# A change to a kernel

A Trainium2 kernel in Tile for eight cores. Each change is traced through the code before it is run; then its result is given, and at the end why.

## The inputs

From the reference program:

~~~python
kernel_name = 'mk_perceiver_d1_seqx_r4_427319'
~~~

The reference program's inputs, by name, type and shape, before any split over the cores:

~~~text
x: bfloat16 [16, 64, 256]
ctx_1024: bfloat16 [16, 1601, 256]
L0_xattn_Wq: bfloat16 [256, 1024]
L0_xattn_Wkv: bfloat16 [256, 2048]
L0_xattn_Wo: bfloat16 [1024, 256]
L0_xattn_ln_g: bfloat16 [256]
L0_xattn_ln_b: bfloat16 [256]
L0_attn_q_heads: bfloat16 [256, 256]
L0_attn_k_heads: bfloat16 [256, 256]
L0_attn_v_heads: bfloat16 [256, 256]
L0_attn_output_proj: bfloat16 [256, 256]
L0_ffn_Wgate: bfloat16 [256, 8]
L0_ffn_bgate: bfloat16 [8]
L0_ffn_W1: bfloat16 [8, 256, 512]
L0_ffn_b1: bfloat16 [8, 512]
L0_ffn_W2: bfloat16 [8, 256, 512]
L0_ffn_b2: bfloat16 [8, 512]
L0_ffn_Wg: bfloat16 [8, 512, 512]
L0_ffn_bg: bfloat16 [8, 512]
L0_ffn_Wl: bfloat16 [8, 512, 512]
L0_ffn_bl: bfloat16 [8, 512]
L0_ffn_W3: bfloat16 [8, 512, 256]
L0_ffn_b3: bfloat16 [8, 256]
~~~

## The kernel

This version passes the check below.

~~~python
import concourse.bass as bass
from contextlib import contextmanager
import concourse.tile as tile
from concourse import mybir
FP32 = mybir.dt.float32
BF16 = mybir.dt.bfloat16
I32 = mybir.dt.int32
ALU = mybir.AluOpType
ACTF = mybir.ActivationFunctionType
RANKS = [list(range(8))]
ALL = ("core_a", "core_b", "hbm")
def input_shard_spec():
    e3 = (ALL, None, None)
    e2 = (ALL, None)
    return {
        "x": e3,
        "ctx_1024": e3,
        "L0_ffn_W1": e3,
        "L0_ffn_W2": e3,
        "L0_ffn_Wg": e3,
        "L0_ffn_Wl": e3,
        "L0_ffn_W3": e3,
        "L0_ffn_b1": e2,
        "L0_ffn_b2": e2,
        "L0_ffn_bg": e2,
        "L0_ffn_bl": e2,
        "L0_ffn_b3": e2,
    }
def kernel(tc, ins, outs):
    nc = tc.nc
    out = outs[0]
    LOOK = 2
    DEN = 1e30
    NK, NT, TAIL, TPAD, EPS = 1601, 13, 65, 80, 1e-5
    with (
        tc.sbuf_pool(name="const", bufs=1) as cp,
        tc.sbuf_pool(name="big", bufs=1) as bp,
        tc.sbuf_pool(name="work", bufs=2) as wp,
        tc.sbuf_pool(name="att", bufs=5) as ap_,
        tc.psum_pool(name="ps_s", bufs=3) as pss,
        tc.psum_pool(name="ps_acc", bufs=1) as psa,
        tc.psum_pool(name="ps_t", bufs=3) as pst,
    ):
        def ps(name):
            return pss.tile([128, 512], FP32, name=name, tag="s")
        def pt(name, dt=FP32):
            return pst.tile([128, 512 if dt == FP32 else 1024], dt, name=name, tag="t")
        zz = cp.tile([128, 512], BF16, name="zz")
        onesc = cp.tile([128, 1], BF16, name="onesc")
        tiny = cp.tile([1, 8], FP32, name="tiny")
        nc.vector.memset(tiny[:], 0.0)
        nc.scalar.activation(tiny[:, 4:8], tiny[:, 0:4], ACTF.Exp)
        nc.vector.memset(zz[:], 0.0)
        xf = cp.tile([128, 256], BF16, name="xf")
        wkv = bp.tile([128, 2, 2048], BF16, name="wkv")
        wq = bp.tile([128, 2, 1024], BF16, name="wq")
        gb = cp.tile([128, 2, 2], BF16, name="gb")
        wkv_d = ins["L0_xattn_Wkv"].rearrange("(h p) n -> p h n", p=128)
        wq_d = ins["L0_xattn_Wq"].rearrange("(h p) n -> p h n", p=128)
        ctx_sb = [bp.tile([128, NT, 256], BF16, name=f"ctx{b}") for b in range(2)]
        xh = [bp.tile([128, NT, 256], BF16, name=f"xh{b}") for b in range(2)]
        xhT = [bp.tile([128, NT, 2, 128], BF16, name=f"xhT{b}") for b in range(2)]
        ctx_d = [ins["ctx_1024"][b, 0:1536, :].rearrange("(p k) d -> p k d", p=128) for b in range(2)]
        def ctx_load(eng, b, k0, k1):
            if k0 < 12:
                eng.dma_start(out=ctx_sb[b][:, k0:min(k1, 12), :], in_=ctx_d[b][:, k0:min(k1, 12), :])
            if k1 == NT:
                eng.dma_start(out=ctx_sb[b][0:TAIL, 12, :], in_=ins["ctx_1024"][b, 1536:NK, :])
        wo = bp.tile([128, 8, 256], BF16, name="wo")
        WA = ("q_heads", "k_heads", "v_heads", "output_proj")
        wa = bp.tile([128, 4, 2, 256], BF16, name="wa")
        waA = bp.tile([128, 4, 2, 2, 128], BF16, name="waA")
        w1 = bp.tile([128, 2, 512], BF16, name="w1")
        w2 = bp.tile([128, 2, 512], BF16, name="w2")
        wg = bp.tile([128, 4, 512], BF16, name="wg")
        wl = bp.tile([128, 4, 512], BF16, name="wl")
        w3 = bp.tile([128, 4, 256], BF16, name="w3")
        fb = cp.tile([128, 4, 4], BF16, name="fb")
        wg9 = cp.tile([128, 2, 9], BF16, name="wg9")
        bg9 = cp.tile([128, 9], BF16, name="bg9")
        b3 = cp.tile([1, 2, 256], BF16, name="b3")
        with tc.manual_schedule(engines={mybir.EngineType.SP}):
            nc.sync.dma_start(out=xf[:], in_=ins["x"].rearrange("b s d -> (b s) d"))
            nc.sync.dma_start(out=wkv[:, :, 0:512], in_=wkv_d[:, :, 0:512])
            ctx_load(nc.sync, 0, 0, 2)
            nc.sync.dma_start(out=wq[:, :, 0:512], in_=wq_d[:, :, 0:512])
            ctx_load(nc.sync, 0, 2, 4)
            nc.sync.dma_start(out=wkv[:, :, 512:1024], in_=wkv_d[:, :, 512:1024])
            nc.sync.dma_start(out=wq[:, :, 512:1024], in_=wq_d[:, :, 512:1024])
            ctx_load(nc.sync, 0, 4, 8)
            nc.sync.dma_start(out=gb[:, 1, :], in_=ins["L0_xattn_ln_b"].rearrange("(h p) -> p h", p=128))
            ctx_load(nc.sync, 0, 8, 13)
            nc.sync.dma_start(out=wkv[:, :, 1024:2048], in_=wkv_d[:, :, 1024:2048])
            ctx_load(nc.sync, 1, 0, 6)
            ctx_load(nc.sync, 1, 6, 13)
            nc.sync.dma_start(out=wo[:], in_=ins["L0_xattn_Wo"].rearrange("(t p) n -> p t n", p=128))
        nc.scalar.dma_start(out=gb[:, 0, :], in_=ins["L0_xattn_ln_g"].rearrange("(h p) -> p h", p=128))
        ident = cp.tile([128, 128], BF16, name="ident")
        mm = cp.tile([128, 2, 256], BF16, name="mm")
        tk = cp.tile([128, 2, 256], BF16, name="tk")
        tv = cp.tile([128, 2, 256], BF16, name="tv")
        cmask = cp.tile([128, 64], BF16, name="cmask")
        cmask8 = cp.tile([128, 8, 64], BF16, name="cmask8")
        keep = cp.tile([128, 8, 64], BF16, name="keep")
        hmask = cp.tile([128, 8, 64], BF16, name="hmask")
        cst = [cp.tile([128, NT, 6], FP32, name=f"cst{b}") for b in range(2)]
        cmv = [cp.tile([128, NT, 2], FP32, name=f"cmv{b}") for b in range(2)]
        crs = [cp.tile([128, NT], FP32, name=f"crs{b}") for b in range(2)]
        gbf = cp.tile([128, 2], FP32, name="gbf")
        mhalf = cp.tile([128, 8], FP32, name="mhalf")
        def warm(n):
            wt = ps("warm")
            for _ in range(n):
                nc.tensor.matmul(wt[:], lhsT=zz[:, 0:128], rhs=zz[:], start=True, stop=True)
        warm(6)
        def rsqrt_ops(dst, var, p, n, tag):
            v = wp.tile([128, n], FP32, name="rv" + tag)
            if tag == "l":
                V = nc.vector
                y = wp.tile([128, n], FP32, name="ry" + tag)
                t = wp.tile([128, n], FP32, name="rt" + tag)
                u = wp.tile([128, n], FP32, name="ru" + tag)
                V.tensor_scalar(out=v[p], in0=var, scalar1=EPS, scalar2=None, op0=ALU.add)
                V.tensor_scalar(out=y[p].bitcast(I32), in0=v[p].bitcast(I32), scalar1=-0.5, scalar2=float(0x5F3759DF), op0=ALU.mult, op1=ALU.add)
                V.scalar_tensor_tensor(out=t[p], in0=y[p], scalar=y[p], in1=v[p], op0=ALU.mult, op1=ALU.mult)
                V.tensor_scalar(out=u[p], in0=t[p], scalar1=0.375, scalar2=-1.25, op0=ALU.mult, op1=ALU.add)
                V.tensor_tensor(out=u[p], in0=u[p], in1=t[p], op=ALU.mult)
                yield V.scalar_tensor_tensor(out=dst, in0=u[p], scalar=1.875, in1=y[p], op0=ALU.add, op1=ALU.mult)
                return
            yield nc.gpsimd.tensor_scalar(out=v[p], in0=var, scalar1=EPS, scalar2=None, op0=ALU.add)
            yield nc.gpsimd.tensor_tensor(out=dst, in0=v[p], in1=mhalf[p, 0:n], op=ALU.pow)
        def layernorm(dst, src, p, tag):
            st = wp.tile([128, 6], FP32, name="st" + tag)
            mv = wp.tile([128, 2], FP32, name="mv" + tag)
            rs = wp.tile([128, 1], FP32, name="rs" + tag)
            nc.vector.bn_stats(st[p], src)
            nc.vector.bn_aggr(mv[p], st[p])
            for _ in rsqrt_ops(rs[p], mv[p, 1:2], p, 1, "l"):
                pass
            nc.vector.tensor_scalar(out=dst, in0=src, scalar1=mv[p, 0:1], scalar2=rs[p], op0=ALU.subtract, op1=ALU.mult)
        def transposes(dst, src, p, nblk, eng):
            n = p.stop - p.start
            t_ = pt("ptr", BF16)
            for i in range(nblk):
                nc.tensor.transpose(t_[:, i * n:(i + 1) * n], src[:, i * 128:(i + 1) * 128], ident[p, p])
            eng(dst, t_[:, 0:nblk * n].rearrange("p (i n) -> p i n", i=nblk))
        def transposes2(dst, src, r, eng):
            t_ = pt("ptr", BF16)
            for i in range(2):
                nc.tensor.transpose(t_[:, i * 128:(i + 1) * 128], src[:, i * 128:(i + 1) * 128], ident[:])
            eng(dst, t_[:, 0:256].rearrange("p (i n) -> p i n", i=2)[:, :, r])
        full = slice(0, 128)
        xn = cp.tile([128, 256], BF16, name="xn")
        xnT = cp.tile([128, 2, 128], BF16, name="xnT")
        qT = cp.tile([128, 2, 8, 64], BF16, name="qT")
        wkT = cp.tile([128, 8, 256], BF16, name="wkT")
        QT = bp.tile([128, 2, 2, 16, 64], BF16, name="QT")
        def wkT_part(j):
            pw = pt("pw")
            for t in range(2):
                for hd in range(2):
                    nc.tensor.matmul(pw[:, t * 256:(t + 1) * 256], lhsT=wkv[:, hd, (2 * j + t) * 128:(2 * j + t + 1) * 128],
                                     rhs=tk[:, hd, :], start=(hd == 0), stop=(hd == 1))
            nc.scalar.copy(wkT[:, 2 * j:2 * j + 2, :], pw[:].rearrange("p (t n) -> p t n", t=2))
        def q_part(b, g, eng=None):
            pq = pt("pq")
            for t in range(4):
                for hd in range(2):
                    nc.tensor.matmul(pq[:, t * 64:(t + 1) * 64], lhsT=wq[:, hd, (4 * g + t) * 128:(4 * g + t + 1) * 128],
                                     rhs=xnT[:, hd, 64 * b:64 * b + 64], start=(hd == 0), stop=(hd == 1))
            dst, src = qT[:, b, 4 * g:4 * g + 4, :], pq[:, 0:256].rearrange("p (t n) -> p t n", t=4)
            if eng:
                eng.tensor_scalar(out=dst, in0=src, scalar1=0.125, scalar2=None, op0=ALU.mult)
            else:
                nc.scalar.activation(dst, src, ACTF.Copy, scale=0.125)
        def q_both():
            pq = pt("pq")
            for t in range(4):
                for hd in range(2):
                    nc.tensor.matmul(pq[:, t * 128:(t + 1) * 128], lhsT=wq[:, hd, (4 + t) * 128:(5 + t) * 128],
                                     rhs=xnT[:, hd, :], start=(hd == 0), stop=(hd == 1))
            for b in range(2):
                nc.scalar.activation(qT[:, b, 4:8, :], pq[:].rearrange("p (t c n) -> p c t n", t=4, c=2)[:, b], ACTF.Copy, scale=0.125)
        def Q_both(par, half):
            pQ = pt("pQ")
            o = 64 * par
            for i in range(4):
                nc.tensor.matmul(pQ[:, i * 128:(i + 1) * 128], lhsT=wkT[o:o + 64, 4 + i, half * 128:half * 128 + 128],
                                 rhs=qT[o:o + 64, :, 4 + i, :], start=True, stop=True)
            for b in range(2):
                dst = QT[:, half, b, 8:16, :].rearrange("p (t two) q -> p two t q", two=2)[:, par]
                nc.scalar.copy(dst, pQ[:].rearrange("p (t c q) -> p c t q", t=4, c=2)[:, b])
        def Q_part(b, g, odd=None):
            for par in range(2):
                pQ = ps("pQ")
                o = 64 * par
                for half in range(2):
                    for i in range(4):
                        nc.tensor.matmul(pQ[:, half * 256 + i * 64:half * 256 + (i + 1) * 64],
                                         lhsT=wkT[o:o + 64, 4 * g + i, half * 128:half * 128 + 128],
                                         rhs=qT[o:o + 64, b, 4 * g + i, :], start=True, stop=True)
                dst = QT[:, :, b, 8 * g:8 * g + 8, :].rearrange("p f (t two) q -> p f two t q", two=2)[:, :, par]
                (odd if odd and par else nc.scalar.copy)(dst, pQ[:].rearrange("p (f t q) -> p f t q", f=2, t=4))
        def stats_ops(b, k0, k1):
            for k in range(k0, k1):
                np_ = 128 if k < 12 else TAIL
                yield nc.vector.bn_stats(cst[b][0:np_, k, :], ctx_sb[b][0:np_, k, :])
            for k in range(k0, k1):
                np_ = 128 if k < 12 else TAIL
                yield nc.vector.bn_aggr(cmv[b][0:np_, k, :], cst[b][0:np_, k, :])
        def chain_ops(b, k0, k1):
            return rsqrt_ops(crs[b][:, k0:k1], cmv[b][:, k0:k1, 1], full, k1 - k0, f"c{k1 - k0}")
        def apply(b, k0, k1):
            for k in range(k0, k1):
                np_ = 128 if k < 12 else TAIL
                nc.vector.tensor_scalar(out=xh[b][0:np_, k, 0:255], in0=ctx_sb[b][0:np_, k, 0:255],
                                        scalar1=cmv[b][0:np_, k, 0:1], scalar2=crs[b][0:np_, k:k + 1],
                                        op0=ALU.subtract, op1=ALU.mult)
        def pe_T(b, k0, k1):
            t_ = pt("ptx", BF16)
            for k in range(k0, k1):
                np_ = 128 if k < 12 else TPAD
                for hd in range(2):
                    c = ((k - k0) * 2 + hd) * 128
                    nc.tensor.transpose(t_[:, c:c + np_], xh[b][0:np_, k, hd * 128:(hd + 1) * 128], ident[0:np_, 0:np_])
            def copy():
                kf = min(k1, 12)
                last = nc.vector.tensor_copy(xhT[b][:, k0:kf, :, :].rearrange("p k h r -> p (k h r)"), t_[:, 0:(kf - k0) * 256])
                if k1 == NT:
                    last = nc.vector.tensor_copy(xhT[b][:, 12, :, 0:TPAD], t_[:, (12 - k0) * 256:(13 - k0) * 256].rearrange("p (h r) -> p h r", h=2)[:, :, 0:TPAD])
                return last
            return copy
        def dma_T(b, k0, k1):
            kf = min(k1, 12)
            nc.sync.dma_start_transpose(
                out=xhT[b][:, k0:kf, :, :].rearrange("p k h r -> p (k h) r"),
                in_=xh[b][:, k0:kf, :].rearrange("p k d -> p (k d)"))
            if k1 == NT:
                nc.sync.dma_start_transpose(out=xhT[b][:, 12, :, 0:TPAD], in_=xh[b][0:TPAD, 12, :])
        done = object()
        def run(*gens):
            gens = list(gens)
            while gens:
                for g in list(gens):
                    if next(g, done) is done:
                        gens.remove(g)
        otms = [cp.tile([128, 4, 64], BF16, name=f"otm{g}") for g in range(2)]
        outT = bp.tile([128, 8, 128], BF16, name="outT")
        UNITS = [(0, 0), (0, 1), (1, 0), (1, 1)]
        OTs = {}
        rcs = cp.tile([128, 32], FP32, name="rcs")
        STEPS = [(u, kt) for u in range(4) for kt in range(NT)]
        ENGS = (mybir.EngineType.PE, mybir.EngineType.Activation, mybir.EngineType.DVE, mybir.EngineType.Pool, mybir.EngineType.SP)
        ats, accs = {}, {}
        bad = cp.tile([1, 1], I32, name="bad")
        def rows(kt):
            return 128 if kt < 12 else TAIL
        def x_scores(i):
            u, kt = STEPS[i]
            b, hh = UNITS[u]
            sp = ps("sp")
            for half in range(2):
                nc.tensor.matmul(sp[0:rows(kt), :], lhsT=xhT[b][:, kt, half, 0:rows(kt)],
                                 rhs=QT[:, half, b, hh * 8:hh * 8 + 8, :].rearrange("p h q -> p (h q)"), start=(half == 0), stop=(half == 1))
            return sp
        def x_exp(i, at):
            m = rows(STEPS[i][1])
            nc.scalar.activation(at[0:m, :], x_scores(i)[0:m, :], ACTF.Exp)
        def x_acc():
            return [psa.tile([128, 512], FP32, name=f"acc{i_}", tag=f"acc{i_}") for i_ in range(2)]
        def x_pv(i, at, acc):
            u, kt = STEPS[i]
            m = rows(kt)
            for half in range(2):
                nc.tensor.matmul(acc[half][:], lhsT=xh[UNITS[u][0]][0:m, kt, half * 128:(half + 1) * 128], rhs=at[0:m, :],
                                 start=(kt == 0), stop=(kt == NT - 1))
        def x_out(acc, OT):
            nc.vector.tensor_copy(OT[0][:], acc[0][:])
            nc.scalar.copy(OT[1][:], acc[1][:])
        def x_max():
            for u in range(4):
                b, hh = UNITS[u]
                mx = wp.tile([128, 512], FP32, name="mx")
                for kt in range(NT):
                    m = rows(kt)
                    sp = x_scores(u * NT + kt)
                    if kt == 0:
                        nc.vector.tensor_copy(mx[:], sp[:])
                    else:
                        nc.vector.tensor_tensor(out=mx[0:m, :], in0=mx[0:m, :], in1=sp[0:m, :], op=ALU.max)
                mrow = wp.tile([1, 512], FP32, name="mrow")
                nc.gpsimd.tensor_reduce(out=mrow[:], in_=mx[:], axis=mybir.AxisListType.C, op=ALU.max)
                nrow = wp.tile([1, 512], BF16, name="nrow")
                nc.vector.tensor_scalar(out=nrow[:], in0=mrow[:], scalar1=-1.0, scalar2=None, op0=ALU.mult)
                nc.gpsimd.dma_start(out=QT[127:128, 1, b, hh * 8:hh * 8 + 8, :].rearrange("p h q -> p (h q)"), in_=nrow[:])
        def main_x(safe=False):
            ops = []
            for i in range(len(STEPS) + LOOK):
                if i < len(STEPS):
                    ops.append((0, i))
                ops.append((1, i - LOOK) if i >= LOOK else None)
            ops = [o for o in ops if o]
            for n in reversed(range(len(ops) - 1)):
                if ops[n][0] == 1 and ops[n][1] > 0 and STEPS[ops[n][1]][1] == 0:
                    ops[n], ops[n + 1] = ops[n + 1], ops[n]
            for kind, i in ops:
                u, kt = STEPS[i]
                if kind == 0:
                    ats[i] = ap_.tile([128, 512], BF16, name="at")
                    x_exp(i, ats[i])
                else:
                    if kt == 0:
                        accs[u] = x_acc()
                    x_pv(i, ats[i], accs[u])
                    if kt == NT - 1:
                        OTs[u] = [wp.tile([128, 512], BF16, name=f"OT{i_}") for i_ in range(2)]
                        x_out(accs[u], OTs[u])
                        start(evac_tail(u, safe), 3)
                yield
        bg = []
        defer = []
        def start(gen, wait=0):
            bg.append([gen, wait])
        def tick():
            for t in list(bg):
                t[1] -= 1
                if t[1] <= 0:
                    w = next(t[0], done)
                    if w is done:
                        bg.remove(t)
                    else:
                        t[1] = w
        def later(n, f):
            defer.append(f if n == 1 else lambda: later(n - 1, f))
        def drive(main, n=None):
            while n is None or n > 0:
                late_ops = defer[:]
                defer.clear()
                fin_ = next(main, done) is done
                if not fin_:
                    tick()
                for f in late_ops:
                    f()
                if fin_:
                    return
                if n is not None:
                    n -= 1
        def flush():
            while bg:
                tick()
        def po_mm(u, g, OT):
            b, hh = UNITS[u]
            r = slice(64 * b, 64 * b + 64)
            po = pt("po")
            for i in range(4):
                h = hh * 8 + g * 4 + i
                for half in range(2):
                    nc.tensor.matmul(po[r, i * 65:(i + 1) * 65], lhsT=OT[half][:, (g * 4 + i) * 64:(g * 4 + i + 1) * 64],
                                     rhs=wv2[:, half, h, :], start=(half == 0), stop=(half == 1))
            po3 = po[r, 0:260].rearrange("p (h e) -> p h e", e=65)
            rc = rcs[:, hh * 8 + g * 4:hh * 8 + g * 4 + 4]
            nc.vector.reciprocal(rc[r].unsqueeze(2), po3[:, :, 64:65])
            otm = otms[g]
            nc.vector.tensor_tensor(out=otm[r], in0=po3[:, :, 0:64], in1=rc[r].unsqueeze(2).to_broadcast([64, 4, 64]), op=ALU.mult)
            return otm
        def po_T(u, g, otm):
            b, hh = UNITS[u]
            r = slice(64 * b, 64 * b + 64)
            t0 = hh * 4 + g * 2
            transposes2(outT[:, t0:t0 + 2, r], otm[:].rearrange("p h e -> p (h e)"), r, nc.vector.tensor_copy)
        def evac_tail(u, safe):
            b, hh = UNITS[u]
            r = slice(64 * b, 64 * b + 64)
            m0 = po_mm(u, 0, OTs[u])
            m1 = po_mm(u, 1, OTs[u])
            if hh == 1:
                py = pt("py")
                for t in range(4):
                    nc.tensor.matmul(py[:, 0:256], lhsT=outT[:, t, :], rhs=wo[:, t, :], start=(t == 0), stop=False)
            yield 3
            po_T(u, 0, m0)
            po_T(u, 1, m1)
            yield 2 - b
            if hh == 1:
                yield from tail(b, py, safe)
        wv2 = bp.tile([128, 2, 16, 65], BF16, name="wv2")
        def wv2_pv(jt, n):
            pv = pt("pv")
            for hd in range(2):
                nc.tensor.matmul(pv[:], lhsT=tv[:, hd, jt * 128:(jt + 1) * 128],
                                 rhs=wkv[:, hd, 1024 + n * 512:1024 + (n + 1) * 512], start=(hd == 0), stop=(hd == 1))
            nc.scalar.copy(wv2[:, jt, 8 * n:8 * n + 8, 0:64], pv[:].rearrange("p (h e) -> p h e", e=64))
        CH = [(0, 1), (1, 2), (2, 3), (3, 4), (4, 6), (6, 8), (8, 10), (10, 13)]
        with tc.manual_schedule(engines={mybir.EngineType.Pool, mybir.EngineType.DVE, mybir.EngineType.PE, mybir.EngineType.Activation}):
            nc.gpsimd.memset(mhalf[:], -0.5)
            nc.gpsimd.memset(ident[:], 1.0)
            nc.gpsimd.affine_select(out=ident[:], in_=ident[:], compare_op=ALU.is_equal, fill=0.0,
                                    base=0, pattern=[[-1, 128]], channel_multiplier=1)
            nc.gpsimd.memset(mm[:, 1, 0:128], 0.0)
            nc.vector.memset(mm[:, 0, 128:256], 0.0)
            nc.vector.tensor_copy(mm[:, 0, 0:128], ident[:])
            nc.vector.tensor_copy(mm[:, 1, 128:256], ident[:])
            nc.gpsimd.affine_select(out=mm[:, 1, :], in_=mm[:, 1, :], compare_op=ALU.not_equal, fill=-1.0,
                                    base=-127, pattern=[[0, 256]], channel_multiplier=1)
            nc.vector.memset(mm[:, :, 255:256], 0.0)
            nc.scalar.copy(gbf[:], gb[:, 0, :])
            for hd in range(2):
                nc.scalar.activation(tk[:, hd, :], mm[:, hd, :], ACTF.Copy, scale=gbf[:, hd:hd + 1])
            for b in range(2):
                nc.gpsimd.memset(xh[b][64:96, 12, :], 0.0)
                nc.gpsimd.memset(xh[b][:, :, 255:256], 1.0)
                nc.gpsimd.memset(cmv[b][:, 12, :], 1.0)
            layernorm(xn[:], xf[:], full, "x")
            wkT_part(0)
            run(stats_ops(0, *CH[0]))
            run(chain_ops(0, *CH[0]))
            transposes(xnT[:], xn[:], full, 2, nc.vector.tensor_copy)
            wkT_part(1)
            st1 = stats_ops(0, *CH[1])
            next(st1)
            q_part(0, 0, nc.vector)
            warm(1)
            run(st1)
            run(chain_ops(0, *CH[1]))
            apply(0, *CH[0])
            Q_part(0, 0)
            pend = pe_T(0, *CH[0])
            wkT_part(2)
            q_both()
            main = main_x()
            def prep0():
                nc.gpsimd.tensor_copy(tv[:], tk[:])
                nc.gpsimd.tensor_copy(tv[:, :, 255:256], gb[:, 1, :].unsqueeze(2))
                nc.gpsimd.memset(wv2[:, :, :, 64:65], 0.0)
                nc.gpsimd.affine_select(out=wv2[:, 1, :, 64:65], in_=wv2[:, 1, :, 64:65], compare_op=ALU.not_equal, fill=1.0,
                                        base=-127, pattern=[[0, 16], [0, 1]], channel_multiplier=1)
                for half in range(2):
                    for par in range(2):
                        Q_both(par, half)
                    yield 3
                for n in range(2):
                    for jt in range(2):
                        wv2_pv(jt, n)
                        yield 2
            def slots(c):
                return sum(2 if k >= LOOK else 1 for k in range(*c))
            for i, c in enumerate(CH):
                if i == 0:
                    continue
                if i + 1 < len(CH):
                    run(stats_ops(0, *CH[i + 1]))
                    run(chain_ops(0, *CH[i + 1]))
                pend()
                apply(0, *c)
                if i == 5:
                    start(prep0(), 4)
                n = slots(CH[i - 1])
                if i == 3:
                    wkT_part(3)
                first = 0 if i < 4 else n // 2
                drive(main, first)
                pend = pe_T(0, *c)
                drive(main, n - first)
            pend()
            for i, nm in enumerate(WA):
                nc.sync.dma_start(out=wa[:, i], in_=ins["L0_attn_" + nm].rearrange("(h p) n -> p h n", p=128))
            for t_, nm in ((w1, "W1"), (w2, "W2"), (wg, "Wg"), (wl, "Wl"), (w3, "W3")):
                nc.sync.dma_start(out=t_[:], in_=ins["L0_ffn_" + nm][0].rearrange("(h p) n -> p h n", p=128))
            waT = {nm: waA[:, i] for i, nm in enumerate(WA)}
            fbf = cp.tile([128, 4, 4], FP32, name="fbf")
            hbg = cp.tile([128, 4], FP32, name="hbg")
            ones1 = cp.tile([1, 128], BF16, name="ones1")
            def ln1():
                for c in ((0, 6), (6, 13)):
                    for k in range(*c):
                        np_ = 128 if k < 12 else TAIL
                        nc.vector.bn_stats(cst[1][0:np_, k, :], ctx_sb[1][0:np_, k, :])
                        nc.vector.bn_aggr(cmv[1][0:np_, k, :], cst[1][0:np_, k, :])
                        yield 1
                    run(chain_ops(1, *c))
                    yield 4
                    for k in range(c[0], c[1]):
                        apply(1, k, k + 1)
                        if k % 2:
                            yield 1
                    dma_T(1, *c)
                nc.sync.dma_start_transpose(out=waA[:].rearrange("p m o i r -> p (m o i) r"), in_=wa[:].rearrange("p m o n -> p (m o n)"))
            def prep1():
                nc.gpsimd.memset(onesc[:], 1.0)
                q_part(1, 0)
                yield 2
                Q_part(1, 0)
                yield 2
                nc.gpsimd.memset(cmask[:], 0.0)
                for b in range(2):
                    r = slice(64 * b, 64 * b + 64)
                    nc.gpsimd.affine_select(out=cmask[r, :], in_=cmask[r, :], compare_op=ALU.is_ge, fill=-30000.0,
                                            base=0, pattern=[[1, 64]], channel_multiplier=-1)
                nc.gpsimd.tensor_copy(cmask8[:], cmask[:].unsqueeze(1).to_broadcast([128, 8, 64]))
                nc.gpsimd.memset(keep[:], 1.0)
                for b in range(2):
                    r = slice(64 * b, 64 * b + 64)
                    nc.gpsimd.affine_select(out=keep[r], in_=keep[r], compare_op=ALU.is_ge, fill=0.0,
                                            base=0, pattern=[[0, 8], [1, 64]], channel_multiplier=-1)
                nc.gpsimd.memset(hmask[:], 1.0)
                nc.gpsimd.affine_select(out=hmask[:], in_=hmask[:], compare_op=ALU.is_ge, fill=0.0,
                                        base=0, pattern=[[-16, 8], [0, 64]], channel_multiplier=1)
                nc.gpsimd.affine_select(out=hmask[:], in_=hmask[:], compare_op=ALU.is_ge, fill=0.0,
                                        base=15, pattern=[[16, 8], [0, 64]], channel_multiplier=-1)
                for i, nm in enumerate(("b1", "b2", "bg", "bl")):
                    nc.gpsimd.dma_start(out=fb[:, i, :], in_=ins["L0_ffn_" + nm][0].rearrange("(h p) -> p h", p=128))
                nc.gpsimd.dma_start(out=wg9[:, :, 0:8], in_=ins["L0_ffn_Wgate"].rearrange("(h p) n -> p h n", p=128))
                nc.gpsimd.dma_start(out=bg9[:, 0:8], in_=ins["L0_ffn_bgate"].rearrange("(o e) -> o e", o=1).to_broadcast([128, 8]))
                nc.gpsimd.dma_start(out=b3[:], in_=ins["L0_ffn_b3"][0:1, :].unsqueeze(1).to_broadcast([1, 2, 256]))
                pid = nc.gpsimd.partition_id()
                nc.gpsimd.dma_start(out=wg9[:, :, 8:9], in_=ins["L0_ffn_Wgate"][:, bass.ds(pid, 1)].rearrange("(h p) n -> p h n", p=128))
                nc.gpsimd.dma_start(out=bg9[:, 8:9], in_=ins["L0_ffn_bgate"][bass.ds(pid, 1)].rearrange("(o e) -> o e", o=1).to_broadcast([128, 1]))
                nc.gpsimd.memset(ones1[:], 2.0)
                nc.gpsimd.tensor_copy(fbf[:], fb[:])
                nc.gpsimd.tensor_scalar(out=hbg[:], in0=fbf[:, 2, :], scalar1=0.5, scalar2=None, op0=ALU.mult)
            x1 = cp.tile([128, 256], FP32, name="x1")
            x2 = cp.tile([128, 256], FP32, name="x2")
            xn1 = cp.tile([128, 256], BF16, name="xn1")
            xn2 = cp.tile([128, 256], BF16, name="xn2")
            va = cp.tile([128, 16, 17], BF16, name="va")
            nc.gpsimd.memset(va[:, :, 16:17], 1.0)
            sa = cp.tile([128, 16, 64], BF16, name="sa")
            rca = rcs[:, 16:32]
            oa = cp.tile([128, 16, 16], BF16, name="oa")
            XW = [128, 132]
            xn2T = [cp.tile([128, XW[b]], BF16, name=f"xn2T{b}") for b in range(2)]
            xall = [bp.tile([128, 8, XW[b]], BF16, name=f"xall{b}") for b in range(2)]
            nc.gpsimd.memset(xn2T[1][:, 128:132], 0.0)
            xn1T = cp.tile([128, 2, 128], BF16, name="xn1T")
            qk = cp.tile([128, 4, 128], BF16, name="qk")
            oaT = cp.tile([128, 2, 128], BF16, name="oaT")
            for t_ in (xn1, xn2, oa, xn1T, qk, oaT, outT, otms[0], otms[1]):
                nc.gpsimd.memset(t_[:], 0.0)
            okt = cp.tile([128, 64], FP32, name="okt")
            def tail(b, py, safe):
                r = slice(64 * b, 64 * b + 64)
                for t in range(4, 8):
                    nc.tensor.matmul(py[:, 0:256], lhsT=outT[:, t, :], rhs=wo[:, t, :], start=False, stop=(t == 7))
                nc.vector.tensor_tensor(out=x1[r], in0=py[r, 0:256], in1=xf[r], op=ALU.add)
                layernorm(xn1[r], x1[r], r, "a")
                yield 6 - b
                transposes2(xn1T[:, :, r], xn1[:], r, nc.vector.tensor_copy)
                yield 1
                pqk = pt("pqk")
                for i, nm in enumerate(("q_heads", "k_heads")):
                    for oh in range(2):
                        c = (i * 2 + oh) * 64
                        for ih in range(2):
                            nc.tensor.matmul(pqk[:, c:c + 64], lhsT=waT[nm][:, oh, ih, :],
                                             rhs=xn1T[:, ih, r], start=(ih == 0), stop=(ih == 1))
                nc.vector.tensor_copy(qk[:, 0:2, r], pqk[:, 0:128].rearrange("p (c n) -> p c n", n=64))
                nc.scalar.copy(qk[:, 2:4, r], pqk[:, 128:256].rearrange("p (c n) -> p c n", n=64))
                qbs = []
                for oh in range(2):
                    qb = wp.tile([128, 8, 64], BF16, name="qb")
                    nc.vector.tensor_tensor(out=qb[:], in0=qk[:, oh, r].unsqueeze(1).to_broadcast([128, 8, 64]), in1=hmask[:], op=ALU.mult)
                    qbs.append(qb)
                pvv = pt("pvv")
                for ih in range(2):
                    nc.tensor.matmul(pvv[:, 0:256], lhsT=xn1T[:, ih, :], rhs=waT["v_heads"][:, :, ih, :], start=(ih == 0), stop=(ih == 1))
                nc.scalar.copy(va[r, :, 0:16], pvv[r, 0:256].rearrange("p (h d) -> p h d", d=16))
                yield 2
                for oh in range(2):
                    def scores(last=True):
                        psc = pt("psc")
                        if safe:
                            nc.tensor.matmul(psc[:], lhsT=ident[:], rhs=cmask8[:].rearrange("p h q -> p (h q)"), start=True, stop=False)
                        nc.tensor.matmul(psc[:], lhsT=qk[:, 2 + oh, :], rhs=qbs[oh][:].rearrange("p h q -> p (h q)"), start=not safe, stop=last)
                        return psc
                    if safe:
                        sc = wp.tile([128, 512], FP32, name="mx")
                        nc.vector.memset(sc[:], -1e30)
                        nc.vector.tensor_copy(sc[r], scores()[r, :])
                        mrow = wp.tile([1, 512], FP32, name="mrow")
                        nc.gpsimd.tensor_reduce(out=mrow[:], in_=sc[:], axis=mybir.AxisListType.C, op=ALU.max)
                        nrow = wp.tile([1, 512], BF16, name="nrow")
                        nc.vector.tensor_scalar(out=nrow[:], in0=mrow[:], scalar1=-0.5, scalar2=None, op0=ALU.mult)
                        psc = scores(False)
                        nc.tensor.matmul(psc[:], lhsT=ones1[:], rhs=nrow[:], start=False, stop=True)
                    else:
                        psc = scores()
                    nc.scalar.activation(sa[r, oh * 8:oh * 8 + 8, :], psc[r, :].rearrange("p (h q) -> p h q", q=64), ACTF.Exp, scale=0.25)
                    if not safe:
                        nc.vector.tensor_tensor(out=sa[r, oh * 8:oh * 8 + 8, :], in0=sa[r, oh * 8:oh * 8 + 8, :], in1=keep[r], op=ALU.mult)
                yield 2
                pav = pt("pav")
                for h in range(16):
                    nc.tensor.matmul(pav[r, h * 17:(h + 1) * 17], lhsT=sa[r, h, :], rhs=va[r, h, :], start=True, stop=True)
                    if h == 7 and b:
                        yield 1
                pav3 = pav[r, 0:272].rearrange("p (h d) -> p h d", d=17)
                nc.vector.reciprocal(rca[r].unsqueeze(2), pav3[:, :, 16:17])
                nc.vector.tensor_tensor(out=oa[r], in0=pav3[:, :, 0:16], in1=rca[r].unsqueeze(2).to_broadcast([64, 16, 16]), op=ALU.mult)
                yield 2
                transposes2(oaT[:, :, r], oa[:].rearrange("p h d -> p (h d)"), r, nc.vector.tensor_copy)
                nc.gpsimd.tensor_scalar(out=okt[r, 0:32], in0=rcs[r], scalar1=1.0 / DEN, scalar2=None, op0=ALU.is_ge)
                nc.gpsimd.tensor_scalar(out=okt[r, 32:64], in0=rcs[r], scalar1=DEN, scalar2=None, op0=ALU.is_le)
                for w in (32, 16, 8, 4, 2, 1):
                    nc.gpsimd.tensor_tensor(out=xn2T[1][r, 128:129] if w == 1 else okt[r, 0:w], in0=okt[r, 0:w], in1=okt[r, w:2 * w], op=ALU.mult)
                yield 1
                pp = pt("pp")
                for ih in range(2):
                    nc.tensor.matmul(pp[:, 0:256], lhsT=oaT[:, ih, :], rhs=waT["output_proj"][:, :, ih, :], start=(ih == 0), stop=(ih == 1))
                nc.vector.tensor_tensor(out=x2[r], in0=pp[r, 0:256], in1=x1[r], op=ALU.add)
                layernorm(xn2[r], x2[r], r, "f")
                yield 6 - b
                transposes2(xn2T[b][:, 0:128].rearrange("p (h f) -> p h f", h=2), xn2[:], r, nc.scalar.copy)
                with tc.collective(replica_groups=RANKS, shared_outs=[xall[b][:]], sems=1) as cc:
                    (recv,) = cc.sems
                    inc = cc.remote_dma_broadcast_einops(xall[b][:], xn2T[b][:], remote_sem=recv, repeat="R p f -> S p R f")
                    cc.wait_inc(recv, inc, acquire=[xall[b][:]])
                yield 1
            wown = [cp.tile([128, 4], FP32, name=f"wown{b}") for b in range(2)]
            ysend = [bp.tile([128, 4, 256], BF16, name=f"ysend{b}") for b in range(2)]
            red = cp.tile([128, 256], BF16, name="red")
            fin = cp.tile([128, 256], BF16, name="fin")
            oall = bp.tile([128, 8, 256], BF16, name="oall")
            outv = out.rearrange("(r b) s d -> b s r d", b=2)
            redo = None
            def gather(b, cc, recv):
                r = slice(64 * b, 64 * b + 64)
                nc.vector.tensor_tensor(out=fin[r], in0=red[r], in1=x2[r], op=ALU.add)
                inc = cc.remote_dma_broadcast_einops(oall[r], fin[r], remote_sem=recv, repeat="R p f -> S p R f")
                cc.wait_inc(recv, inc, acquire=[oall[r]])
            def store(b):
                nc.sync.dma_start(out=outv[b], in_=oall[64 * b:64 * b + 64])
            def xcols(b, ih):
                return xall[b][:, :, ih * 64:ih * 64 + 64].rearrange("p s (i j) -> p i s j", j=16)
            def gate(b):
                xcc = wp.tile([128, 2, 4, 128], BF16, name="xcc")
                for ih in range(2):
                    nc.gpsimd.tensor_copy(xcc[:, ih].rearrange("p i (s j) -> p i s j", j=16), xcols(b, ih))
                yield 8 if b else 10
                pg = pt("pg")
                for i in range(4):
                    for ih in range(2):
                        nc.tensor.matmul(pg[:, i * 9:(i + 1) * 9], lhsT=xcc[:, ih, i, :], rhs=wg9[:, ih, :], start=(ih == 0), stop=(ih == 1))
                if b == 1:
                    nc.tensor.matmul(pg[0:1, 64:72], lhsT=onesc[:], rhs=xall[1][:, :, 128], start=True, stop=True)
                gt = wp.tile([128, 4, 9], FP32, name="gt")
                nc.vector.tensor_tensor(out=gt[:], in0=pg[:, 0:36].rearrange("p (i e) -> p i e", e=9),
                                        in1=bg9[:].unsqueeze(1).to_broadcast([128, 4, 9]), op=ALU.add)
                if b == 1:
                    okc = cp.tile([1, 1], FP32, name="okc")
                    nc.vector.tensor_reduce(out=okc[:], in_=pg[0:1, 64:72], axis=mybir.AxisListType.X, op=ALU.min)
                    nc.vector.tensor_scalar(out=bad[:], in0=okc[:], scalar1=127.5, scalar2=None, op0=ALU.is_lt)
                g8 = wp.tile([128, 4, 8], FP32, name="g8")
                for i in range(4):
                    nc.vector.max(g8[:, i, :], gt[:, i, 0:8])
                dd = wp.tile([128, 2, 4], FP32, name="dd")
                nc.gpsimd.tensor_tensor(out=dd[:, 0, :], in0=gt[:, :, 8], in1=g8[:, :, 0], op=ALU.subtract)
                nc.gpsimd.tensor_tensor(out=dd[:, 1, :], in0=g8[:, :, 1], in1=g8[:, :, 0], op=ALU.subtract)
                yield 4
                ge = wp.tile([128, 2, 4], FP32, name="ge")
                nc.scalar.activation(ge[:], dd[:], ACTF.Exp)
                sel = wp.tile([128, 4], FP32, name="sel")
                nc.vector.tensor_tensor(out=sel[:], in0=gt[:, :, 8], in1=g8[:, :, 1], op=ALU.is_ge)
                nc.gpsimd.tensor_tensor(out=sel[:], in0=sel[:], in1=ge[:, 0, :], op=ALU.mult)
                gs = wp.tile([128, 4], FP32, name="gs")
                nc.gpsimd.tensor_scalar(out=gs[:], in0=ge[:, 1, :], scalar1=2.0, scalar2=2.0, op0=ALU.mult, op1=ALU.add)
                yield 4
                gr = wp.tile([128, 4], FP32, name="gr")
                nc.vector.reciprocal(gr[:], gs[:])
                nc.gpsimd.tensor_tensor(out=wown[b][:], in0=sel[:], in1=gr[:], op=ALU.mult)
            def ffn(b, spare_dve):
                nonlocal redo
                xc = [xcols(b, ih) for ih in range(2)]
                z = wp.tile([128, 4, 512], BF16, name="z")
                o = wp.tile([128, 4, 512], BF16, name="o")
                def y_start(pool):
                    py = [pool("pyy"), pool("pyy")]
                    for p_ in py:
                        nc.tensor.matmul(p_[:], lhsT=ones1[:], rhs=b3[:].rearrange("p i n -> p (i n)"), start=True, stop=False)
                    return py
                if not spare_dve:
                    py = y_start(pt)
                def pair(n):
                    if n % 2:
                        pa, pb = (psa.tile([128, 512], FP32, name=f"facc{i_}", tag=f"acc{i_}") for i_ in range(2))
                    else:
                        pa, pb = ps("pa"), ps("pb")
                    return pa[:], pb[:]
                for ft in range(4):
                    fs = slice(ft * 128, (ft + 1) * 128)
                    pa, pb = pair(ft)
                    for ih in range(2):
                        nc.tensor.matmul(pa, lhsT=w1[:, ih, fs], rhs=xc[ih], start=(ih == 0), stop=(ih == 1))
                    ta = wp.tile([128, 512], BF16, name="ta")
                    nc.scalar.activation(ta[:], pa, ACTF.Identity, bias=fbf[:, 0, ft:ft + 1])
                    yield
                    for ih in range(2):
                        nc.tensor.matmul(pb, lhsT=w2[:, ih, fs], rhs=xc[ih], start=(ih == 0), stop=(ih == 1))
                    if spare_dve:
                        tb = wp.tile([128, 512], BF16, name="tb")
                        nc.scalar.activation(tb[:], pb, ACTF.Identity, bias=fbf[:, 1, ft:ft + 1])
                        nc.gpsimd.tensor_tensor(out=z[:, ft, :], in0=ta[:], in1=tb[:], op=ALU.mult)
                    else:
                        nc.vector.scalar_tensor_tensor(out=z[:, ft, :], in0=pb, scalar=fbf[:, 1, ft:ft + 1], in1=ta[:], op0=ALU.add, op1=ALU.mult)
                    yield
                prs, gps, held = {}, {}, []
                def run_now(f):
                    f()
                def after_a(ft):
                    th = wp.tile([128, 512], BF16, name="th")
                    gg = wp.tile([128, 512], BF16, name="gg")
                    gp = gps[ft] = wp.tile([128, 512], BF16, name=f"gp{ft % 3}")
                    pa = prs[ft][0]
                    def acts():
                        nc.scalar.activation(th[:], pa, ACTF.Tanh, bias=hbg[:, ft:ft + 1], scale=0.5)
                        nc.scalar.activation(gg[:], pa, ACTF.Identity, bias=fbf[:, 2, ft:ft + 1])
                    def prod():
                        nc.vector.scalar_tensor_tensor(out=gp[:], in0=th[:], scalar=1.0, in1=gg[:], op0=ALU.add, op1=ALU.mult)
                    if spare_dve:
                        acts() if ft == 2 else later(1, lambda: (acts(), later(2 if ft == 1 else 1, prod)))
                        if ft == 2:
                            later(1, prod)
                    else:
                        acts()
                        (held.append if ft == 3 else run_now)(prod)
                def after_b(ft):
                    pb = prs[ft][1]
                    if spare_dve:
                        lb = wp.tile([128, 512], BF16, name="lb")
                        nc.scalar.activation(lb[:], pb, ACTF.Identity, bias=fbf[:, 3, ft:ft + 1])
                        op = lambda: nc.gpsimd.tensor_tensor(out=o[:, ft, :], in0=gps[ft][:], in1=lb[:], op=ALU.mult)
                        later(3 if ft == 1 else 2, op)
                    else:
                        for c in ([slice(0, 256), slice(256, 512)] if ft == 3 else [slice(0, 512)]):
                            nc.vector.scalar_tensor_tensor(out=o[:, ft, c], in0=pb[:, c], scalar=fbf[:, 3, ft:ft + 1], in1=gps[ft][:, c], op0=ALU.add, op1=ALU.mult)
                        if ft == 2:
                            held.pop()()
                seq = [(w_, 0, k) for k in range(3) for w_ in range(2)] + [(0, 1, k) for k in range(3)]
                seq += [(0, 0, 3), (1, 0, 3), (0, 1, 3)]
                for w_, ft in ((1, 1), (0, 2), (0, 3), (1, 2), (1, 3)):
                    seq += [(w_, ft, k) for k in range(4)]
                for j, (w_, ft, k) in enumerate(seq):
                    if ft not in prs:
                        prs[ft] = pair(ft)
                    nc.tensor.matmul(prs[ft][w_], lhsT=(wg, wl)[w_][:, k, ft * 128:(ft + 1) * 128], rhs=z[:, k, :], start=(k == 0), stop=(k == 3))
                    if k == 3:
                        (after_a, after_b)[w_](ft)
                    if j % 2:
                        yield
                def y_mm(i, k):
                    dst = py[i // 2][:, (i % 2) * 256:(i % 2) * 256 + 256]
                    nc.tensor.matmul(dst, lhsT=o[:, k, i * 128:(i + 1) * 128], rhs=w3[:, k, :], start=False, stop=(k == 3 and i % 2 == 1))
                if spare_dve:
                    py = y_start(ps)
                if spare_dve:
                    for i in range(4):
                        for k in range(2):
                            y_mm(i, k)
                        if i < 3:
                            yield
                else:
                    for k in range(3):
                        for i in range(4):
                            y_mm(i, k)
                if spare_dve:
                    for i in range(4):
                        y_mm(i, 2)
                yield
                for i in range(4):
                    y_mm(i, 3)
                for i in range(4):
                    src = py[i // 2][:, (i % 2) * 256:(i % 2) * 256 + 256]
                    if spare_dve or i in (2, 3):
                        nc.scalar.activation(ysend[b][:, i, :], src, ACTF.Copy, scale=wown[b][:, i:i + 1])
                    else:
                        nc.vector.tensor_scalar(out=ysend[b][:, i, :], in0=src, scalar1=wown[b][:, i:i + 1], scalar2=None, op0=ALU.mult)
                r = slice(64 * b, 64 * b + 64)
                with tc.collective(replica_groups=RANKS, shared_outs=[red[r]] + ([oall[r]] if b else []), shared_ins=[ysend[b][:]], sems=1 + b) as cc:
                    recv = cc.sems[0]
                    inc = cc.remote_dma_broadcast_einops(red[r], ysend[b][:], remote_sem=recv, reduce="R (S j) i f -> S (i j) f", op=ALU.add)
                    cc.wait_inc(recv, inc, acquire=[red[r]])
                    if b:
                        if redo is None:
                            redo = nc.values_load(bad[0:1, 0:1], engines=ENGS, min_val=0, max_val=1)
                        gather(b, cc, cc.sems[1])
                if b:
                    store(b)
                yield
            def finish(b):
                r = slice(64 * b, 64 * b + 64)
                with tc.collective(replica_groups=RANKS, shared_outs=[oall[r]], sems=1) as cc:
                    gather(b, cc, cc.sems[0])
                store(b)
                yield 1
            start(ln1())
            drive(main, 2 * (CH[-1][1] - CH[-1][0]))
            start(prep1())
            drive(main, 2 * 46 - LOOK - 2 * CH[-1][1])
            start(gate(0))
            drive(main)
            drive(ffn(0, True))
            flush()
            start(finish(0), 16)
            start(gate(1), 2)
            drive(ffn(1, False))
            flush()
            with tc.If(redo != 0, preferred_fallthrough_block=False):
                x_max()
                drive(main_x(True))
                flush()
                for b in range(2):
                    run(gate(b))
                    drive(ffn(b, b == 0))
                    flush()
                    if b == 0:
                        run(finish(b))
~~~

## The check

Each version is built for the chip and then run in the instruction-level simulator with its race detector on. The run must end, and the outputs must be finite and agree with the reference within bounds. A version can fail by a data race, a semaphore race, a deadlock, NaN or inf, wrong values, a read of memory that it has not written, or a refusal by the build. The simulator fills memory that was never written with NaN and refuses most reads of bytes that still belong to an earlier tile. Tile gives a tile its slot at its first write; tiles of one tag take their slots in the order in which the code first writes them, while other ready work may be reordered; a deadlock over slots is found when the kernel is built.

## Change 1, to the kernel above

~~~diff
--- before.py
+++ after.py
@@ -244,7 +244,7 @@
                 for g in list(gens):
                     if next(g, done) is done:
                         gens.remove(g)
-        otms = [cp.tile([128, 4, 64], BF16, name=f"otm{g}") for g in range(2)]
+        otm = cp.tile([128, 4, 64], BF16, name="otm")
         outT = bp.tile([128, 8, 128], BF16, name="outT")
         UNITS = [(0, 0), (0, 1), (1, 0), (1, 1)]
         OTs = {}
@@ -348,38 +348,37 @@
         def flush():
             while bg:
                 tick()
-        def po_mm(u, g, OT):
+        def po_mm(u, OT):
             b, hh = UNITS[u]
-            r = slice(64 * b, 64 * b + 64)
             po = pt("po")
-            for i in range(4):
-                h = hh * 8 + g * 4 + i
+            for t in range(4):
                 for half in range(2):
-                    nc.tensor.matmul(po[r, i * 65:(i + 1) * 65], lhsT=OT[half][:, (g * 4 + i) * 64:(g * 4 + i + 1) * 64],
-                                     rhs=wv2[:, half, h, :], start=(half == 0), stop=(half == 1))
-            po3 = po[r, 0:260].rearrange("p (h e) -> p h e", e=65)
-            rc = rcs[:, hh * 8 + g * 4:hh * 8 + g * 4 + 4]
-            nc.vector.reciprocal(rc[r].unsqueeze(2), po3[:, :, 64:65])
-            otm = otms[g]
-            nc.vector.tensor_tensor(out=otm[r], in0=po3[:, :, 0:64], in1=rc[r].unsqueeze(2).to_broadcast([64, 4, 64]), op=ALU.mult)
-            return otm
-        def po_T(u, g, otm):
+                    for par in range(2):
+                        o = 64 * par
+                        nc.tensor.matmul(po[o:o + 64, t * 65:(t + 1) * 65], lhsT=OT[half][:, (2 * t + par) * 64:(2 * t + par + 1) * 64],
+                                         rhs=wv2[:, half, hh * 8 + 2 * t + par, :], start=(t + half + par == 0), stop=(t == 3 and half == 1 and par == 1))
+            po3 = po[:, 0:260].rearrange("p (t e) -> p t e", e=65)
+            rc = rcs[:, u * 4:u * 4 + 4]
+            nc.vector.reciprocal(rc.unsqueeze(2), po3[:, :, 64:65])
+            nc.vector.tensor_tensor(out=otm[:], in0=po3[:, :, 0:64], in1=rc.unsqueeze(2).to_broadcast([128, 4, 64]), op=ALU.mult)
+        def po_T(u):
             b, hh = UNITS[u]
-            r = slice(64 * b, 64 * b + 64)
-            t0 = hh * 4 + g * 2
-            transposes2(outT[:, t0:t0 + 2, r], otm[:].rearrange("p h e -> p (h e)"), r, nc.vector.tensor_copy)
+            t_ = pt("ptr", BF16)
+            for t in range(4):
+                for par in range(2):
+                    o = slice(64 * par, 64 * par + 64)
+                    nc.tensor.transpose(t_[o, t * 64:(t + 1) * 64], otm[o, t, :], ident[o, o])
+            nc.vector.tensor_copy(outT[:, hh * 4:hh * 4 + 4, 64 * b:64 * b + 64], t_[:, 0:256].rearrange("p (t q) -> p t q", t=4))
         def evac_tail(u, safe):
             b, hh = UNITS[u]
             r = slice(64 * b, 64 * b + 64)
-            m0 = po_mm(u, 0, OTs[u])
-            m1 = po_mm(u, 1, OTs[u])
+            po_mm(u, OTs[u])
             if hh == 1:
                 py = pt("py")
                 for t in range(4):
                     nc.tensor.matmul(py[:, 0:256], lhsT=outT[:, t, :], rhs=wo[:, t, :], start=(t == 0), stop=False)
             yield 3
-            po_T(u, 0, m0)
-            po_T(u, 1, m1)
+            po_T(u)
             yield 2 - b
             if hh == 1:
                 yield from tail(b, py, safe)
@@ -534,7 +533,7 @@
             xn1T = cp.tile([128, 2, 128], BF16, name="xn1T")
             qk = cp.tile([128, 4, 128], BF16, name="qk")
             oaT = cp.tile([128, 2, 128], BF16, name="oaT")
-            for t_ in (xn1, xn2, oa, xn1T, qk, oaT, outT, otms[0], otms[1]):
+            for t_ in (xn1, xn2, oa, xn1T, qk, oaT, outT):
                 nc.gpsimd.memset(t_[:], 0.0)
             okt = cp.tile([128, 64], FP32, name="okt")
             def tail(b, py, safe):
@@ -598,10 +597,11 @@
                 nc.vector.tensor_tensor(out=oa[r], in0=pav3[:, :, 0:16], in1=rca[r].unsqueeze(2).to_broadcast([64, 16, 16]), op=ALU.mult)
                 yield 2
                 transposes2(oaT[:, :, r], oa[:].rearrange("p h d -> p (h d)"), r, nc.vector.tensor_copy)
-                nc.gpsimd.tensor_scalar(out=okt[r, 0:32], in0=rcs[r], scalar1=1.0 / DEN, scalar2=None, op0=ALU.is_ge)
-                nc.gpsimd.tensor_scalar(out=okt[r, 32:64], in0=rcs[r], scalar1=DEN, scalar2=None, op0=ALU.is_le)
-                for w in (32, 16, 8, 4, 2, 1):
-                    nc.gpsimd.tensor_tensor(out=xn2T[1][r, 128:129] if w == 1 else okt[r, 0:w], in0=okt[r, 0:w], in1=okt[r, w:2 * w], op=ALU.mult)
+                if b:
+                    nc.gpsimd.tensor_scalar(out=okt[:, 0:32], in0=rcs[:], scalar1=1.0 / DEN, scalar2=None, op0=ALU.is_ge)
+                    nc.gpsimd.tensor_scalar(out=okt[:, 32:64], in0=rcs[:], scalar1=DEN, scalar2=None, op0=ALU.is_le)
+                    for w in (32, 16, 8, 4, 2, 1):
+                        nc.gpsimd.tensor_tensor(out=xn2T[1][:, 128:129] if w == 1 else okt[:, 0:w], in0=okt[:, 0:w], in1=okt[:, w:2 * w], op=ALU.mult)
                 yield 1
                 pp = pt("pp")
                 for ih in range(2):
~~~

### Trace

1. The hunks, in order.
   - `otms` (two tiles) becomes one const tile `otm` [128,4,64] BF16.
   - `po_mm` makes one PSUM tile `po` (tag "t", 3 slots) instead of two. Heads 2t go to partitions 0-63 and heads 2t+1 to 64-127, in columns t*65 to t*65+64. The start and stop flags change. `rcs` is indexed `u*4:u*4+4` on all 128 partitions.
   - `po_T` does eight 64x64 transposes into one "ptr" tile, then one copy into `outT`.
   - `evac_tail` calls each helper once.
   - The memset list loses `otms`.
   - The `okt` block runs only for b = 1, over all partitions.

2. Shapes of `po_mm`. `OT[half][:, (2t+par)*64 : ...+64]` is [128,64], so K = 128 and M = 64. `wv2[:, half, hh*8+2t+par, :]` is [128,65]. The output is 64 partitions by 65 fp32 columns. For t = 3 the columns are 195-259, so 260*4 = 1040 bytes lie within a 2 KiB bank. The head index ends at 8+6+1 = 15. Shapes close.

3. Flags of `po_mm`, by hand with `start=(t + half + par == 0)`.
   - Trip t=0, half=0, par=0: start True, partitions 0-63, columns 0-64.
   - Trip t=0, half=0, par=1: start False, partitions 64-127, columns 0-64.
   - t=0, half=1: both False.
   - t=1, half=0, par=0: False, columns 65-129. par=1: False.
   - t=3, half=1, par=1: False, with stop.

   Exactly one of sixteen matmuls carries start, and it writes partitions 0-63.

4. Does that one start cover both halves? The Trainium skill's PSUM page says the zero region is the whole 2 KiB bank times the 32-partition quadrants that the matmul writes. For partitions 0-63 those are quadrants 0 and 1. For par=0 this suffices: bits are clear on the whole bank there, each t's half=0 overwrites, and half=1 adds. For par=1, quadrants 2 and 3, no matmul of this tile clears anything. The result depends on the bits left by the slot's previous user.

5. Could those bits happen to be clear? A 2-byte transpose clears the bits and sets none, so after a previous "ptx" or "ptr" user the first matmul without start would overwrite in the quadrants it wrote. The tag "t" tiles before unit 0's `po` decide.
   - The CH loop drives 1+1+2+2+4+4+4 = 18 main steps. Its last `pe_T` (i=7) comes near step 16.
   - `prep0` is started at i=5 with wait 4, around step 10. It makes four `pQ` tiles, then four `pv` tiles near steps 16, 18, 20 and 22.
   - Then `drive(main, 6)` reaches about step 24, and `prep1` calls `q_part(1, 0)`, which makes a `pq`.
   - Unit 0's last PV is near step 27, and its tail waits 3 more.

   The last three "t" tiles before `po` are therefore about `pv`, `pv`, `pq`. Each is an fp32 matmul result on all 128 partitions: `pv` covers columns 0-511, `pq` columns 0-255. No transpose follows them in the tag before `po`. If `po` takes a `pv` slot, the bits of quadrants 2 and 3 are set over at least columns 0-255.

6. Consequence for unit 0. Where the slot's last user left the bits set, a par=1 matmul with half=0 finds set bits and adds to the old `pv` or `pq` numbers; in a `pv` slot the first par=1 matmul (t=0, half=0) already does. In a `pv` slot the same holds for t=1, 2 and 3. Column 64, the softmax denominator, gets a foreign number as well. `nc.vector.reciprocal(rc.unsqueeze(2), po3[:, :, 64:65])` inverts the polluted sum, and the multiply spreads it over `otm[64:128]`. All odd heads of batch 0's first half are then wrong. The old data are finite projections, so NaN is not implied.

7. Is the stale addition instead a refused read? The accumulating matmul is a write into its own tile, and the later VectorE read touches bytes this tile has written. The printed lines show no reader of unwritten bytes, so the polluted sum goes on as ordinary numbers.

8. Transposes. For par=1, `otm[64:128, t, :]` with `ident[o, o]` goes to `t_[64:128, ...]`: row tile 64, column tile 64. For par=0 both are 0. Could these collide in the bank? The skill's measured PSUM collision between row tiles is in one bank times quadrant, and here the quadrants differ (0-1 against 2-3). Its quoted AWS guide, however, forbids different row tiles in one bank at once, without that exemption. The passing `Q_part` gives each par its own tile. A bank conflict remains possible but is not settled.

9. Transposed layout. `t_[64*par+e, t*64+q]` is head hh*8+2t+par. It lands in `outT[:, hh*4+t, 64b+q]`, which matches `wo` rows (t, p) with 128 rows for two heads. Width 64 is even with unit step, so 2-byte pairs are aligned. This closes.

10. The removed memset of `otms`: `otm[:]` is written on all partitions before `po_T` reads it. `outT` is still zeroed for the M=128 `py` matmuls. This closes.

11. `rcs` and `okt`. Units 0-3 fill columns 0-15 on 128 partitions, and `rca` fills 16-31 for each b. At b = 1 all are written before `okt`. `xn2T[1]` is sent only in b = 1's tail, after `okt`. This closes. A polluted denominator may also trip `bad` and the safe pass, whose `po_mm` has the same flags.

12. Weighing. The missing start on partitions 64-127 is met at unit 0. The row-tile question of step 8 is later and only possible. The forecast is finite outputs that disagree with the reference.

Verdict before the run: it gives wrong values (chance of passing: 10 in 100).

### Result

The version read memory that it had not written, or went out of bounds.

~~~text
concourse.bass_interp.WorkerFailure: Worker process crashed during simulation: 1 (exit code 1), 2 (exit code 1), 3 (exit code 1), 4 (exit code 1), 5 (exit code 1), 6 (exit code 1), 7 (exit code 1), 8 (exit code 1)
Worker 1 raised RuntimeError: Attempt to read data for psum tensor po_699 (id: 50) accessed memory that's potentially conflicting with
- pv_573 (line 47, id: 39)
~~~

## Trying a fix

Steps 3 to 5 found this fault: `po_699` is unit 0's `po`, and `pv_573` the old tile whose set bits make a par=1 matmul add. Step 7 erred: that addition reads the accumulator, and the simulator refuses it. Partitions 64-127 need their own start.

~~~diff
--- before.py
+++ after.py
@@ -357,5 +357,5 @@
                         o = 64 * par
                         nc.tensor.matmul(po[o:o + 64, t * 65:(t + 1) * 65], lhsT=OT[half][:, (2 * t + par) * 64:(2 * t + par + 1) * 64],
-                                         rhs=wv2[:, half, hh * 8 + 2 * t + par, :], start=(t + half + par == 0), stop=(t == 3 and half == 1 and par == 1))
+                                         rhs=wv2[:, half, hh * 8 + 2 * t + par, :], start=(half == 0), stop=(half == 1))
             po3 = po[:, 0:260].rearrange("p (t e) -> p t e", e=65)
             rc = rcs[:, u * 4:u * 4 + 4]
~~~

Each of the eight head outputs now starts with its own clear, so no matmul adds to `pv` numbers. A par=1 start clears only quadrants 2 and 3, leaving the open par=0 sum alone, and later starts meet finished columns only. Tile counts and space stay the same. The remaining risk is `po_T`, whose 64-row transposes use two row tiles in one bank, though in different quadrants. That is less likely to fail than to pass. Chance of passing: 80 in 100.

The patched version passed the check.

The run confirms that the refused read is gone and the outputs agree with the reference; the patched version was not run on a chip. The patch cures the fault: each head's columns get a start in the quadrants that they occupy. It gives up nothing of the merged `po` tile, only the single start and stop. The run does not settle the row tiles of `po_T`, and no second place with the missing start shows.

## Why change 1 failed

The rule is on the Trainium skill's PSUM page: a start matmul clears the written-bits of its bank only in the quadrants that it writes, and a matmul without start adds where a bit is set. The kernel before the change gave every head `start=(half == 0)` on the same `po[r, ...]` that its sum then used, so no sum relied on a start in other quadrants.

A chip would be harmed: by the same page it would add the old numbers of the tag's slot to the odd heads and raise no error (not run).

The trace in hindsight. Steps 3 to 6 found the cause. Step 7 went wrong: "The accumulating matmul is a write into its own tile". Step 6 had just said that a par=1 matmul "finds set bits and adds to the old `pv` or `pq` numbers"; an add reads its destination, and those bytes were another tile's. The check as printed says that the simulator "refuses most reads of bytes that still belong to an earlier tile". Set beside step 6, that line gives a refused read before any value reaches an output, so the wrong values forecast in step 12 could not come first.

Step 8 left a row-tile conflict open. The two pars of `po_T` write different quadrants, while the collision that the skill measured between row tiles was in one bank and quadrant; its quoted AWS guide forbids two row tiles in one bank at once. The patched version keeps the same two row tiles in one bank and passed the check; that settles nothing about the chip.

To carry over. When matmul groups that write different 32-partition quadrants are merged into one PSUM tile, check that each quadrant is covered by a start matmul before any other matmul of the tile writes there. Where one is missing and old bits are set, the first matmul there reads the slot's former tile, which this simulator refuses before wrong values appear.
